# Final layer norm of the expert stage: more homes for the streamed units, including the two raw weight buffers, with a new measuring, loading and storing schedule

A Trainium2 kernel in raw Bass, reviewed for correctness before it was run.

## The reference

~~~python
import numpy as np
import jax
import jax.numpy as jnp
def _softmax(x, axis=-1):
    return jax.nn.softmax(x, axis=axis)
def _gelu(x):
    return jax.nn.gelu(x, approximate=True)
def _silu(x):
    return jax.nn.silu(x)
def _sigmoid(x):
    return jax.nn.sigmoid(x)
def _layernorm(x, axis=-1, eps=1e-05):
    m = jnp.mean(x, axis=axis, keepdims=True)
    v = jnp.var(x, axis=axis, keepdims=True)
    return (x - m) / jnp.sqrt(v + eps)
def _scatter_add(tgt, idx, src, axis=0):
    return tgt.at[idx].add(src)
def _segment_sum(src, seg, n):
    return jax.ops.segment_sum(src, seg, n)
kernel_name = 'mk_seq_postln_d1_jaxref_r2_fc9136'
def setup_inputs(seed: int=0):
    np.random.seed(seed)
    _w = jnp.asarray
    def _L0_attn_setup():
        import jax, jax.numpy as jnp
        import numpy as np
        import math
        D_MODEL = 512
        N_HEADS = 16
        D_HEAD = D_MODEL // N_HEADS
        LSR_RANK = 32
        B, T = (4, 1024)
        key = jax.random.key(seed)
        ks = jax.random.split(key, 11)
        s = 1.0 / math.sqrt(D_MODEL)
        x = jax.random.normal(ks[0], (B, T, D_MODEL), dtype=jnp.float32)
        Wq = jax.random.uniform(ks[1], (D_MODEL, D_MODEL), minval=-s, maxval=s)
        bq = jax.random.uniform(ks[2], (D_MODEL,), minval=-s, maxval=s)
        Wk = jax.random.uniform(ks[3], (D_MODEL, D_MODEL), minval=-s, maxval=s)
        bk = jax.random.uniform(ks[4], (D_MODEL,), minval=-s, maxval=s)
        Wv = jax.random.uniform(ks[5], (D_MODEL, D_MODEL), minval=-s, maxval=s)
        bv = jax.random.uniform(ks[6], (D_MODEL,), minval=-s, maxval=s)
        Wo = jax.random.uniform(ks[7], (D_MODEL, D_MODEL), minval=-s, maxval=s)
        bo = jax.random.uniform(ks[8], (D_MODEL,), minval=-s, maxval=s)
        Wq_lsr = jax.random.normal(ks[9], (N_HEADS, D_HEAD, LSR_RANK)) / math.sqrt(D_HEAD)
        Wk_lsr = jax.random.normal(ks[10], (N_HEADS, D_HEAD, LSR_RANK)) / math.sqrt(D_HEAD)
        return {'x': x, 'Wq': Wq, 'bq': bq, 'Wk': Wk, 'bk': bk, 'Wv': Wv, 'bv': bv, 'Wo': Wo, 'bo': bo, 'Wq_lsr': Wq_lsr, 'Wk_lsr': Wk_lsr}
    _L0_attn_in = _L0_attn_setup()
    def _L0_ffn_setup():
        import jax, jax.numpy as jnp
        import numpy as np
        import math
        B, L, D = (4, 2048, 512)
        F = 2048
        E = 16
        CAP_FACTOR = 1.0
        EPS = 1e-05
        key = jax.random.key(seed)
        ks = jax.random.split(key, 8)
        std = 0.02
        return {'x': jax.random.normal(ks[0], (B, L, D), dtype=jnp.float32), 'norm_weight': jnp.ones((D,), dtype=jnp.float32), 'router_weight': jax.random.normal(ks[1], (E, D), dtype=jnp.float32) * std, 'router_bias': jnp.zeros((E,), dtype=jnp.float32), 'fc1_weight': jax.random.normal(ks[2], (E, F, D), dtype=jnp.float32) * std, 'fc1_bias': jnp.zeros((E, F), dtype=jnp.float32), 'fc2_weight': jax.random.normal(ks[3], (E, D, F), dtype=jnp.float32) * std, 'fc2_bias': jnp.zeros((E, D), dtype=jnp.float32)}
    _L0_ffn_in = _L0_ffn_setup()
    _d = {'L0_attn_x': _L0_attn_in['x'], 'L0_attn_Wq': _L0_attn_in['Wq'], 'L0_attn_bq': _L0_attn_in['bq'], 'L0_attn_Wk': _L0_attn_in['Wk'], 'L0_attn_bk': _L0_attn_in['bk'], 'L0_attn_Wv': _L0_attn_in['Wv'], 'L0_attn_bv': _L0_attn_in['bv'], 'L0_attn_Wo': _L0_attn_in['Wo'], 'L0_attn_bo': _L0_attn_in['bo'], 'L0_attn_Wq_lsr': _L0_attn_in['Wq_lsr'], 'L0_attn_Wk_lsr': _L0_attn_in['Wk_lsr'], 'L0_ffn_norm_weight': _L0_ffn_in['norm_weight'], 'L0_ffn_router_weight': _L0_ffn_in['router_weight'], 'L0_ffn_router_bias': _L0_ffn_in['router_bias'], 'L0_ffn_fc1_weight': _L0_ffn_in['fc1_weight'], 'L0_ffn_fc1_bias': _L0_ffn_in['fc1_bias'], 'L0_ffn_fc2_weight': _L0_ffn_in['fc2_weight'], 'L0_ffn_fc2_bias': _L0_ffn_in['fc2_bias']}
    _x0 = _d['L0_attn_x']
    _d['L0_attn_x'] = jax.random.normal(jax.random.fold_in(jax.random.key(seed), 1), (8, 1024, 512), dtype=_x0.dtype)
    del _x0
    return _d
def reference(L0_attn_x, L0_attn_Wq, L0_attn_bq, L0_attn_Wk, L0_attn_bk, L0_attn_Wv, L0_attn_bv, L0_attn_Wo, L0_attn_bo, L0_attn_Wq_lsr, L0_attn_Wk_lsr, L0_ffn_norm_weight, L0_ffn_router_weight, L0_ffn_router_bias, L0_ffn_fc1_weight, L0_ffn_fc1_bias, L0_ffn_fc2_weight, L0_ffn_fc2_bias):
    def _L0_attn_ref(x, Wq, bq, Wk, bk, Wv, bv, Wo, bo, Wq_lsr, Wk_lsr):
        import jax, jax.numpy as jnp
        import numpy as np
        import math
        D_MODEL = 512
        N_HEADS = 16
        D_HEAD = D_MODEL // N_HEADS
        LSR_RANK = 32
        B, T = (4, 1024)
        Bq, Tq, _ = x.shape
        def split_heads(y):
            return y.reshape(Bq, Tq, N_HEADS, D_HEAD).transpose(0, 2, 1, 3)
        q = split_heads(x @ Wq.T + bq)
        k = split_heads(x @ Wk.T + bk)
        v = split_heads(x @ Wv.T + bv)
        q_lr = jnp.einsum('bhtd,hdr->bhtr', q, Wq_lsr)
        k_lr = jnp.einsum('bhtd,hdr->bhtr', k, Wk_lsr)
        scale = 1.0 / math.sqrt(max(LSR_RANK, 1))
        scores = jnp.einsum('bhir,bhjr->bhij', q_lr, k_lr) * scale
        causal_mask = jnp.triu(jnp.ones((Tq, Tq), dtype=bool), k=1)
        scores = jnp.where(causal_mask, jnp.float32(-jnp.inf), scores)
        attn = jax.nn.softmax(scores, axis=-1)
        y = jnp.einsum('bhij,bhjd->bhid', attn, v)
        y = y.transpose(0, 2, 1, 3).reshape(Bq, Tq, D_MODEL)
        return y @ Wo.T + bo
    def _L0_ffn_ref(x, norm_weight, router_weight, router_bias, fc1_weight, fc1_bias, fc2_weight, fc2_bias):
        import jax, jax.numpy as jnp
        import numpy as np
        import math
        B, L, D = (4, 2048, 512)
        F = 2048
        E = 16
        CAP_FACTOR = 1.0
        EPS = 1e-05
        b, l, d = x.shape
        n_tokens = b * l
        n_experts = router_weight.shape[0]
        capacity = max(1, math.ceil(CAP_FACTOR * n_tokens / n_experts))
        top_k = min(capacity, n_tokens)
        xf = x.reshape(n_tokens, d)
        rms = jnp.sqrt(jnp.mean(xf * xf, axis=-1, keepdims=True) + EPS)
        xn = xf / rms * norm_weight
        logits = xn @ router_weight.T + router_bias
        probs = jax.nn.softmax(logits, axis=-1)
        _, idx = jax.lax.top_k(logits.T, top_k)
        xe = xn[idx]
        h = jnp.einsum('ecd,efd->ecf', xe, fc1_weight) + fc1_bias[:, None, :]
        h = jax.nn.gelu(h, approximate=False)
        y = jnp.einsum('ecf,edf->ecd', h, fc2_weight) + fc2_bias[:, None, :]
        gates = jnp.take_along_axis(probs.T, idx, axis=1)
        flat_idx = idx.reshape(-1)
        contrib = (y * gates[:, :, None]).reshape(-1, d)
        output = jnp.zeros((n_tokens, d), dtype=x.dtype).at[flat_idx].add(contrib)
        gate_sums = jnp.zeros((n_tokens, 1), dtype=x.dtype).at[flat_idx].add(gates.reshape(-1, 1))
        assigned = gate_sums > 0
        output = jnp.where(assigned, output / jnp.where(assigned, gate_sums, 1.0), output)
        return output.reshape(b, l, d)
    x = L0_attn_x
    x = _layernorm(x + _L0_attn_ref(x, L0_attn_Wq, L0_attn_bq, L0_attn_Wk, L0_attn_bk, L0_attn_Wv, L0_attn_bv, L0_attn_Wo, L0_attn_bo, L0_attn_Wq_lsr, L0_attn_Wk_lsr), axis=-1)
    x = _layernorm(x + _L0_ffn_ref(x, L0_ffn_norm_weight, L0_ffn_router_weight, L0_ffn_router_bias, L0_ffn_fc1_weight, L0_ffn_fc1_bias, L0_ffn_fc2_weight, L0_ffn_fc2_bias), axis=-1)
    return x
_drawn_inputs = setup_inputs
def setup_inputs(seed=0):
    import zlib
    import numpy as np
    out = dict(_drawn_inputs(seed))
    spreads = {'L0_ffn_norm_weight': (1.0, 0.2),
     'L0_ffn_router_bias': (0.0, 0.8),
     'L0_ffn_fc1_bias': (0.0, 0.1),
     'L0_ffn_fc2_bias': (0.0, 0.1)}
    factors = {'L0_attn_bq': 34.506, 'L0_attn_bk': 64.0, 'L0_attn_bv': 3.304}
    for name, (base, spread) in spreads.items():
        noise = np.random.default_rng([zlib.crc32(name.encode()), seed]).standard_normal(out[name].shape)
        drawn = base * np.exp(spread * noise) if base else spread * noise
        out[name] = jnp.asarray(drawn.astype(out[name].dtype))
    for name, factor in factors.items():
        out[name] = (out[name] * factor).astype(out[name].dtype)
    return out
~~~

## The kernel before

This version passed the check below.

Parts that the change does not touch are left out, as marked.

~~~python
from contextlib import ExitStack
import numpy as np
import concourse.bass as bass
from concourse import mybir
F32 = mybir.dt.float32
F32R = mybir.dt.float32r
BF16 = mybir.dt.bfloat16
I32 = mybir.dt.int32
U32 = mybir.dt.uint32
ALU = mybir.AluOpType
ACT = mybir.ActivationFunctionType
AX = mybir.AxisListType
P = 128
D = 512
DC = D // P
HEADS = 16
DH = 32
HG = P // DH
GROUPS = HEADS // HG
T = 1024
TT = T // P
HALF = 512
EPS = 1e-5
SCALE = 1.0 / float(np.sqrt(DH))
MASKED = -(2.0 ** 120)
HI, LO = 0, 1
E_N = 16
TABLE = D + E_N
QT = HALF // P
Q_STRIPS = (HI, LO, HI)
K_STRIPS = (HI, HI, LO)
MAX_STRIP = 96
def raw(ap):
    return ap.bitcast(F32)
def plain(eng, semaphore, value, passed):
    eng.wait_ge(semaphore, value)
    eng.sem_inc(passed, 1)
def build_weights(nc, w, scratch, keep):
    with ExitStack() as ctx:
        sb = lambda name, shape, dt=F32: ctx.enter_context(nc.sbuf_tensor(name, shape, dt))
        sem = lambda name: ctx.enter_context(nc.semaphore(name))
# ... lines 42 to 54 left out
        ps_fold = ctx.enter_context(nc.psum_tensor("ps_fold", [P, GROUPS, P], F32))
        ps_wq = ctx.enter_context(nc.psum_tensor("ps_wq", [P, GROUPS, DC * P], F32))
        ps_bias = ctx.enter_context(nc.psum_tensor("ps_bias", [P, HALF], F32))
        ps_bo = ctx.enter_context(nc.psum_tensor("ps_bo", [P, D], F32))
# ... lines 59 to 150 left out
PROB_BUFS = 4
DEN_PIECES = 4
TURN_LAG = 2
RING = 3
SCORE_BANKS = 3
AHEAD = 2
MAX_AFTER = (0, 2, 2, 0, 1, 2, 0, 1, 2, 0, 2, 0, 1, 0, 1, 2, 0, 0, 0, 1,
             0, 3, 1, 0, 1, 1, 1, 0, 1, 0, 2, 1, 1, 0, 1, 1, 1, 1, 1, 1,
             0, 3, 0, 1, 0, 1, 1, 1, 1, 1, 0, 1, 1, 0, 1, 1, 0, 0, 0, 0)
PROJ_AFTER = (47, 49, 50, 50)
JOIN_AFTER = 58
INVERT_AFTER = ((40, 44, 48, 49), (0, 0, 0, 14))
# ... lines 163 to 218 left out
def build_attention(nc, w, x_dram, xT_dram, x1_dram, table, logits_dram, scratch, keep, NB):
    with ExitStack() as ctx:
        sb = lambda name, shape, dt=F32: ctx.enter_context(nc.sbuf_tensor(name, shape, dt))
        ps = lambda name, shape, dt=F32: ctx.enter_context(nc.psum_tensor(name, shape, dt))
        sem = lambda name: ctx.enter_context(nc.semaphore(name))
# ... lines 224 to 273 left out
        N_CONSTS = 5
        STRIPS = 16 * 2 * len(Q_STRIPS)
        steps, maxes = attend_steps(), max_steps()
        NE, NM = len(steps), len(maxes)
# ... lines 278 to 281 left out
        N_DIAG = 2 * sum(diagonal)
        def masked_through(k):
            return 2 * sum(diagonal[:k + 1])
        def slot_of(k, pair):
            return (2 * k + pair + 2) % PROB_BUFS
        assert PROB_BUFS == 4 and (2 * NE) % PROB_BUFS == 0
# ... lines 288 to 312 left out
        def seen_by(b, item, lead=False):
            if lead:
                return lead_seen[item]
            return (last_seen if b == NB - 1 else batch_seen)[item]
        def await_parts(eng, passed, b, g, lead=False):
            _, at, off = scope(b, lead)
            for i in (2, 3):
# ... lines 320 to 326 left out
        def _(sp):
# ... lines 328 to 377 left out
            def store(b, t):
                sp.wait_ge(x1_ready, b * TT + t + 1)
                sp.dma_start(x1_dram[bass.ds(b * T + t * P, P), :], x1[:, t % 2]).then_inc(x1_out[t % 2], 16)
                sp.wait_ge(xn_ready, b * TT + t + 1)
                sp.dma_start(table[bass.ds(b * T + t * P, P), 0:D], xn[:, t % 2]).then_inc(xn_out[t % 2], 16)
# ... lines 383 to 401 left out
        def _(pool):
# ... lines 403 to 416 left out
            def split_x(n, piece):
# ... lines 418 to 427 left out
                if c == DC - 1:
                    ins.then_inc(x_split, 1)
            def mask_probs(b, g, k, pair):
                c0 = steps[k][2]
                s = (b * GROUPS + g) * NE + k
# ... lines 433 to 581 left out
        def _(act):
            def run(b, lead=False):
                order, at, off = scope(b, lead)
                for item in order:
# ... lines 586 to 613 left out
                    elif kind == "maxT":
# ... lines 615 to 618 left out
                        else:
                            act.wait_ge(m_sent, 32 * n)
                        act.activation(mneg[:, HI, :], src[0:HG * TT, 0:P], ACT.Copy, scale=-1.0).then_inc(mneg_hi, 1)
                        act.wait_ge(bank_free[bank], off[bank] + turn + 1)
                        dst = q_ops[:, (item[1] + 1) % 2]
# ... lines 624 to 644 left out
            def exps(b, g, k, h):
# ... lines 646 to 654 left out
                act.activation(probs[:, slot_of(k, h // 2), h % 2, c0:HALF], st[:, (HG * k + h) % SCORE_BANKS, c0:HALF],
                               ACT.Exp, scale=SCALE).then_inc(exp_done, 1)
            act.wait_ge(x_in, 16)
            for c in range(DC):
# ... lines 659 to 753 left out
F_N = 2048
FC = F_N // P
BLK = 4
NBLK = FC // BLK
def build_selection(nc, table, logits_dram, list_dram, NB):
    N = NB * T
    CAP = N // E_N
    ROWS = E_N * NB
    NCH = N // P
    LO_N = 32
    HI_N = max(CAP // LO_N, 1)
    with ExitStack() as ctx:
        sb = lambda name, shape, dt=F32: ctx.enter_context(nc.sbuf_tensor(name, shape, dt))
        ps = lambda name, shape, dt=F32: ctx.enter_context(nc.psum_tensor(name, shape, dt))
        sem = lambda name: ctx.enter_context(nc.semaphore(name))
# ... lines 769 to 836 left out
        BITS = 31
        SEARCHES = 1 + (BITS - 1) // 2
# ... lines 839 to 879 left out
        def _(act):
# ... lines 881 to 883 left out
            def copy_list(it, r):
                act.wait_ge(list_mm, 2 * it + r + 1)
                await_twin(act, joined, it, r)
                act.activation(parts[:, r], ps_list[:, r, 0:LO_N], ACT.Copy).then_inc(list_copied, 1)
            def run(it, last):
                for r in range(2):
                    act.wait_ge(rows_ready, 2 * it + r + 1)
# ... lines 891 to 898 left out
        def _(pe):
# ... lines 900 to 922 left out
            def join_list(it, r):
                await_twin(pe, list_ready, it, r)
                plain(pe, list_copied, 2 * it + r + 1, pe_passed)
                pe.matmul(join_bank[r], join[:], parts[:, r, :],
                          start=True, stop=True).then_inc(joined, 1)
            def run(it, last):
                for r in range(2):
                    e = 2 * it + r
# ... lines 931 to 942 left out
        def _(dve):
# ... lines 944 to 952 left out
            dve.wait_ge(x_in, 16)
            then(dve.tensor_scalar(junk[:], x[:], 0.0, None, ALU.is_ge, ALU.add, accum_out=small[:, 0:1]))
            dve.memset(ones[:], 1.0).then_inc(counted, 1)
            dve.wait_ge(made, 5)
            then(dve.tensor_copy(iota[:], iota_i[:]))
            dve.wait_ge(grouped, 1)
            then(dve.tensor_scalar(small[:, 1:2], ps_cnt[:, 0:1], float(CAP), None, ALU.is_ge))
            then(dve.tensor_scalar(small[:, 2:3], small[:, 1:2], 2.0, -1.0, ALU.mult, ALU.add))
            then(dve.tensor_scalar(small[:, 3:4], small[:, 1:2], float(2 * CAP - N - 1), float(N - CAP + 1),
                                   ALU.mult, ALU.add))
            then(dve.tensor_scalar(xs[:], x[:], small[:, 2:3], None, ALU.mult))
            then(dve.memset(thr[:], 0))
            then(dve.memset(bits[:], 1 << (BITS - 1)))
            def search(i, done):
                dve.tensor_tensor(cand[:], thr[:].to_broadcast([ROWS, 3]), bits[:], ALU.bitwise_or).then_inc(d, 1)
                dve.wait_ge(d, done + 1)
                for j, mark in enumerate((junk, gt, eq)):
                    ins = dve.tensor_scalar(mark[:], xs[:], cand[:, j:j + 1].bitcast(F32), None, ALU.is_ge, ALU.add,
                                            accum_out=counts[:, j:j + 1])
                ins.then_inc(counted, 1)
                dve.tensor_scalar(bits[:], bits[:], 2, None, ALU.logical_shift_right).then_inc(d, 1)
                dve.wait_ge(grouped, i + 2)
                dve.wait_ge(d, done + 2)
                dve.tensor_tensor(keep[:], ps_cnt[:, 5:8], small[:, 3:4].to_broadcast([ROWS, 3]), ALU.is_ge
                                  ).then_inc(d, 1)
                for j in range(3):
                    plain(dve, d, done + 3 + j, passed)
                    dve.copy_predicated(thr[:], keep[:, j:j + 1].bitcast(U32), cand[:, j:j + 1]).then_inc(d, 1)
                dve.wait_ge(d, done + 6)
            PER = 6
            search(0, step[0])
# ... lines 984 to 989 left out
            step[0] = first + SEARCHES * PER
            then(dve.tensor_scalar(small[:, 7:8], thr[:].bitcast(F32), small[:, 2:3], None, ALU.mult))
            then(dve.tensor_scalar(gt[:], x[:], small[:, 7:8], None, ALU.is_gt, ALU.add, accum_out=small[:, 5:6]))
            then(dve.tensor_scalar(eq[:], x[:], small[:, 7:8], None, ALU.is_equal))
            dve.tensor_tensor_scan(scan[:], ones[:], eq[:], 0.0, ALU.mult, ALU.add).then_inc(tallied, 1)
            dve.wait_ge(offset, 1)
# ... lines 996 to 1007 left out
            dve.wait_ge(pos_turned, 1)
            then(dve.tensor_scalar(place[:].rearrange("p e s b -> p b (e s)"), ps_pos[:], -1.0, None, ALU.add))
            places = place[:].rearrange("p e s b -> p e (s b)")
            then(dve.tensor_scalar(row_i[:], places, 5, None, ALU.arith_shift_right))
            then(dve.tensor_scalar(col_i[:], places, LO_N - 1, None, ALU.bitwise_and))
            then(dve.tensor_copy(row[:], row_i[:]))
            then(dve.tensor_copy(col[:], col_i[:]))
# ... lines 1015 to 1024 left out
            def write_list(it, r):
                dve.wait_ge(joined, 2 * it + r + 1)
                dve.wait_ge(list_out[r], 16 * it)
                dve.tensor_copy(lists[:, r], join_bank[r]).then_inc(list_ready, 1)
            def run(it, last):
                for r in range(2):
                    e = 2 * it + r
                    await_twin(dve, list_mm, it, r)
                    dve.tensor_tensor(oh_row[:, r], row[:, bass.ds(e, 1), :].to_broadcast([P, HI_N, NCH]),
                                      iota[:, 0:HI_N, :], ALU.is_equal).then_inc(rows_ready, 1)
                    dve.tensor_tensor(oh_col[:, r], col[:, bass.ds(e, 1), :].to_broadcast([P, LO_N, NCH]),
                                      iota[:], ALU.is_equal)
                    dve.wait_ge(rows_ready, e + 1)
                    dve.tensor_tensor(oh_tok[:, r, 1], oh_row[:, r], cid[:].unsqueeze(1).to_broadcast([P, HI_N, NCH]),
                                      ALU.mult).then_inc(onehots, 1)
                    if e_before(it, r):
                        write_list(it - 1, r)
            each(dve, run)
            for r in range(2):
                write_list(E_N // 2 - 1, r)
Z_BUFS = 5
Z_OWN = 4
FIRST_UNIT_AT = 3
def build_experts(nc, w, table, list_dram, x1_dram, out_dram, NB):
    N = NB * T
    CAP = N // E_N
    CT = CAP // P
    UNITS = N // HALF
    PAIRS = UNITS // 2
    with ExitStack() as ctx:
        sb = lambda name, shape, dt=F32: ctx.enter_context(nc.sbuf_tensor(name, shape, dt))
        ps = lambda name, shape, dt=F32: ctx.enter_context(nc.psum_tensor(name, shape, dt))
        sem = lambda name: ctx.enter_context(nc.semaphore(name))
        idx = sb("m_idx", [P, 2, CT], U32)
        xg = sb("m_rows", [P, 2, CT, TABLE])
        xe = sb("m_tokens_t", [P, 2, 2, DC, CAP], F32R)
        w1 = sb("m_w1_raw", [P, 2, DC, BLK * P])
        w2 = sb("m_w2_raw", [P, 2, BLK, D])
        w1s = sb("m_w1_parts", [P, 2, 2, DC, BLK * P], F32R)
        w2s = sb("m_w2_parts", [P, 2, 2, BLK, D], F32R)
        h = sb("m_hidden", [P, 2, CAP])
        hs = sb("m_hidden_parts", [P, 2, 2, CAP], F32R)
        b1 = sb("m_b1", [P, 2, FC])
        b2 = sb("m_b2", [P, 2, D])
        gates = sb("m_gates", [P, 2, CT])
        out = sb("m_out", [P, CT, D])
        ident = sb("m_ident", [P, P])
        z = sb("f_z", [P, Z_OWN, QT, D])
        stats = sb("f_stats", [P, 2, QT, 6])
        mv = sb("f_mv", [P, UNITS + 1, QT, 2])
        std = sb("f_std", [P, UNITS + 1, QT])
        rstd = sb("f_rstd", [P, UNITS + 1, QT])
        shift = sb("f_shift", [P, UNITS + 1, QT])
        eps = sb("f_eps", [P, 1])
        ps_t = ps("m_ps_t", [P, 2, HALF])
# ... lines 1080 to 1085 left out
        b_in = [sem(f"b_in{r}") for r in range(2)]
        passed = sem("m_passed")
        w_hi, w_lo = sem("w_hi"), sem("w_lo")
        t_full, xe_hi, xe_lo, gate_ready = sem("m_t_full"), sem("xe_hi"), sem("xe_lo"), sem("gate_ready")
        h_full, gelu_done, h_hi, h_lo, fc2_done = sem("h_full"), sem("gelu_done"), sem("h_hi"), sem("h_lo"), sem("fc2_done")
        y_copied, out_ready, scattered, consts, zeroed = (sem("y_copied"), sem("out_ready"), sem("scattered"),
                                                          sem("m_consts"), sem("m_zeroed"))
        z_in = [sem(f"f_in{b}") for b in range(Z_BUFS)]
        z_out = [sem(f"f_out{b}") for b in range(Z_BUFS)]
        stats_ready, mv_ready, std_ready, rstd_ready, shift_ready = (
            sem("f_stats_ready"), sem("f_mv_ready"), sem("f_std_ready"), sem("f_rstd_ready"), sem("f_shift_ready"))
        z_act, z_pool, rows_in, mixed, rows_out = (
            sem("f_z_act"), sem("f_z_pool"), sem("f_rows_in"), sem("f_mixed"), sem("f_rows_out"))
        eps_ready = sem("f_eps_ready")
        block = ctx.enter_context(nc.Block())
        def each_pair(eng, run):
            with eng.Fori(0, E_N // 2 - 1) as it:
                run(it, False)
            run(E_N // 2 - 1, True)
        def has_next(last, r):
            return not (last and r == 1)
        tokens = lambda dram, u: dram[u * HALF:(u + 1) * HALF, :].rearrange("(p t) d -> p t d", p=P)
        rows = xg[:, 1, :, 0:D]
        def unit(u):
            b = u % Z_BUFS
            if b < Z_OWN:
                return z[:, b]
            return xg[:, 0, :, 0:D]
        def unit_use(u):
            return u // Z_BUFS + 1
        TURN_AT = {6: (0, 1), 9: (2, 3)}
        PIECES = 4
        @block.sync
        def _(sp):
            def load_block(e, e_slot_free, blk):
                q = blk % 2
                if e_slot_free is not None:
                    sp.wait_ge(w_lo, e_slot_free)
                sp.dma_start(w1[:, q], w["w1T"][bass.ds(e, 1)].rearrange("a (c p) f -> p (a c) f", p=P)
                             [:, :, blk * BLK * P:(blk + 1) * BLK * P]).then_inc(w1_in[q], 16)
                sp.dma_start(w2[:, q], w["w2T"][bass.ds(e, 1), blk * BLK * P:(blk + 1) * BLK * P, :].rearrange(
                    "a (f p) n -> p (a f) n", p=P)).then_inc(w2_in[q], 16)
            def load_small(e, r):
# ... lines 1129 to 1132 left out
            load_small(0, 0)
            load_block(0, None, 0)
            load_block(0, None, 1)
            def run(it, last):
                for r in range(2):
                    e = 2 * it + r
                    for blk in range(NBLK):
                        if blk == 1 and has_next(last, r):
                            sp.wait_ge(scattered, 16 * CT * e)
                            load_small(e + 1, 1 - r)
                        nb = blk + 2
                        if not has_next(last, r) and blk == 1:
                            for u in range(Z_BUFS):
                                if u == 0:
                                    sp.wait_ge(scattered, 16 * CT * (E_N - 1))
                                load_unit(u)
                        if nb < NBLK:
                            load_block(e, PIECES * (e * NBLK + blk + 1), nb)
                        elif has_next(last, r):
                            load_block(e + 1, PIECES * (e * NBLK + blk + 1), nb - NBLK)
            def load_unit(u):
                sp.dma_start(unit(u), tokens(x1_dram, u)).then_inc(z_in[u % Z_BUFS], 16)
            each_pair(sp, run)
            for u in range(UNITS):
                sp.wait_ge(z_act, u + 1)
                sp.wait_ge(z_pool, u + 1)
                sp.dma_start(tokens(out_dram, u), unit(u)).then_inc(z_out[u % Z_BUFS], 16)
                if u > 0 and u - 1 + Z_BUFS < UNITS:
                    sp.wait_ge(z_out[(u - 1) % Z_BUFS], 16 * unit_use(u - 1))
                    load_unit(u - 1 + Z_BUFS)
            for u in range(UNITS - Z_BUFS, UNITS):
                sp.wait_ge(z_out[u % Z_BUFS], 16 * unit_use(u))
            sp.wait_ge(rows_out, 16 * CT)
        @block.gpsimd
        def _(pool):
            pool.memset(eps[:], EPS).then_inc(eps_ready, 1)
            pool.memset(ident[:], 0.0).then_inc(zeroed, 1)
            pool.wait_ge(zeroed, 1)
            pool.affine_select(out=ident[:], in_=ident[:], compare_op=ALU.not_equal, fill=1.0, base=0,
                               pattern=[[-1, P]], channel_multiplier=1).then_inc(consts, 1)
            def gather(e, r, count):
                plain(pool, idx_in[r], 16 * count, passed)
                for j in range(CT):
                    pool.indirect_dma_start(out=xg[:, r, j, :], out_offset=None, in_=table[:, :],
                                            in_offset=bass.IndirectOffsetOnAxis(ap=idx[:, r, j:j + 1], axis=0)
                                            ).then_inc(gathered[r], 16)
            def run(it, last):
                for r in range(2):
                    e = 2 * it + r
                    if has_next(last, r):
                        pool.wait_ge(xe_lo, DC * e + 1)
                        pool.wait_ge(gate_ready, e)
                        gather(e + 1, 1 - r, it + r + 1)
                    pool.wait_ge(scattered, 16 * CT * e)
                    if not has_next(last, r):
                        finish_all()
                        continue
                    for j in range(CT):
                        plain(pool, out_ready, CT * e + j + 1, passed)
                        pool.indirect_dma_start(out=x1_dram[:, :], out_offset=bass.IndirectOffsetOnAxis(
                            ap=idx[:, r, j:j + 1], axis=0), in_=out[:, j, :], in_offset=None,
                            compute_op=ALU.add).then_inc(scattered, 16)
            def finish_all():
                for j in range(CT):
                    pool.indirect_dma_start(out=rows[:, j, :], out_offset=None, in_=x1_dram[:, :],
                                            in_offset=bass.IndirectOffsetOnAxis(ap=idx[:, 1, j:j + 1], axis=0)
                                            ).then_inc(rows_in, 16)
                for u in range(UNITS):
                    plain(pool, shift_ready, u // 2 + 1, passed)
                    for t in range(QT // 2, QT):
                        ins = pool.tensor_scalar(unit(u)[:, t, :], unit(u)[:, t, :], rstd[:, u, t:t + 1],
                                                 shift[:, u, t:t + 1], ALU.mult, ALU.add)
                    ins.then_inc(z_pool, 1)
                for b in range(Z_BUFS):
                    plain(pool, z_out[b], 16 * ((UNITS - 1 - b) // Z_BUFS + 1), passed)
                for j in range(CT):
                    plain(pool, out_ready, CT * (E_N - 1) + j + 1, passed)
                    pool.indirect_dma_start(out=out_dram[:, :], out_offset=bass.IndirectOffsetOnAxis(
                        ap=idx[:, 1, j:j + 1], axis=0), in_=out[:, j, :], in_offset=None).then_inc(rows_out, 16)
            gather(0, 0, 1)
            each_pair(pool, run)
            pool.wait_ge(rows_out, 16 * CT)
        @block.scalar
        def _(act):
            def split_hi(B, q, piece):
                n = 2 * (piece % 2)
                if piece < 2:
                    act.activation(w1s[:, q, HI, n:n + 2, :], w1[:, q, n:n + 2, :], ACT.Copy).then_inc(w_hi, 1)
                else:
                    act.activation(w2s[:, q, HI, n:n + 2, :], w2[:, q, n:n + 2, :], ACT.Copy).then_inc(w_hi, 1)
            def token_hi(r, c, cc):
                act.wait_ge(t_full, cc + 1)
# ... lines 1225 to 1228 left out
            act.wait_ge(w2_in[0], 16)
            for piece in range(PIECES):
                split_hi(0, 0, piece)
            for c in range(DC):
                token_hi(0, c, c)
            def run(it, last):
                for r in range(2):
                    e = 2 * it + r
                    act.wait_ge(b_in[r], 32 * (it + 1))
                    for f in range(FC):
                        k = e * FC + f
                        blk = f // BLK
                        act.wait_ge(h_full, k + 1)
                        act.wait_ge(h_lo, k)
                        act.activation(h[:, f % 2, :], ps_h[:, f % 2, 0:CAP], ACT.Gelu, bias=b1[:, r, f:f + 1]
                                       ).then_inc(gelu_done, 1)
                        if blk < NBLK - 1 or has_next(last, r):
                            B, q = e * NBLK + blk + 1, (blk + 1) % 2
                            if f % BLK == 0:
                                use = (it * 2 + r) * (NBLK // 2) + (blk + 1) // 2
                                act.wait_ge(w1_in[q], 16 * (use + 1))
                                act.wait_ge(w2_in[q], 16 * (use + 1))
                                act.wait_ge(fc2_done, BLK * (B - 1) + 1)
                            split_hi(B, q, f % BLK)
                        if has_next(last, r) and f in TURN_AT:
                            for c in TURN_AT[f]:
                                token_hi(1 - r, c, DC * (e + 1) + c)
                        if not has_next(last, r):
                            pair, odd = divmod(f - FIRST_UNIT_AT - 2, 2)
                            if pair >= 0 and not odd:
                                root(pair)
                            if pair >= 0 and odd:
                                finish_pair(pair)
            def root(pair):
                act.wait_ge(mv_ready, 2 * pair + 2)
                act.activation(std[:, 2 * pair:2 * pair + 2], mv[:, 2 * pair:2 * pair + 2, :, 1], ACT.Sqrt, bias=eps[:]
                               ).then_inc(std_ready, 1)
            def finish_pair(pair):
                act.wait_ge(shift_ready, pair + 1)
                for u in (2 * pair, 2 * pair + 1):
                    for t in range(QT // 2):
                        ins = act.activation(unit(u)[:, t, :], unit(u)[:, t, :], ACT.Identity,
                                             scale=rstd[:, u, t:t + 1], bias=shift[:, u, t:t + 1])
                    ins.then_inc(z_act, 1)
            act.wait_ge(eps_ready, 1)
            each_pair(act, run)
            done = (FC - FIRST_UNIT_AT - 2) // 2
            for pair in range(done, PAIRS):
                if pair > done or (FC - FIRST_UNIT_AT - 2) % 2 == 0:
                    root(pair)
                finish_pair(pair)
            act.wait_ge(mv_ready, UNITS + 1)
            act.activation(std[:, UNITS], mv[:, UNITS, :, 1], ACT.Sqrt, bias=eps[:]).then_inc(std_ready, 1)
            act.wait_ge(shift_ready, PAIRS + 1)
            for j in range(CT):
                act.activation(out[:, j, :], out[:, j, :], ACT.Identity, scale=rstd[:, UNITS, j:j + 1],
                               bias=shift[:, UNITS, j:j + 1]).then_inc(out_ready, 1)
        @block.vector
        def _(dve):
            def split_lo(q, piece, n_done):
                dve.wait_ge(w_hi, n_done + 1)
                n = 2 * (piece % 2)
                if piece < 2:
                    dve.tensor_tensor(w1s[:, q, LO, n:n + 2, :], w1[:, q, n:n + 2, :], raw(w1s[:, q, HI, n:n + 2, :]),
                                      ALU.subtract).then_inc(w_lo, 1)
                else:
                    dve.tensor_tensor(w2s[:, q, LO, n:n + 2, :], w2[:, q, n:n + 2, :], raw(w2s[:, q, HI, n:n + 2, :]),
                                      ALU.subtract).then_inc(w_lo, 1)
            def token_lo(r, c, cc):
                dve.wait_ge(xe_hi, cc + 1)
                dve.tensor_tensor(xe[:, r, LO, c, :], ps_t[:, c % 2, 0:CAP], raw(xe[:, r, HI, c, :]), ALU.subtract
                                  ).then_inc(xe_lo, 1)
            def read_gates(e, r, count):
                dve.wait_ge(gathered[r], 16 * CT * count)
                dve.tensor_copy(gates[:, r, :], xg[:, r, :, bass.ds(e + D, 1)].rearrange("p j a -> p (j a)")
                                ).then_inc(gate_ready, 1)
            dve.wait_ge(gelu_done, 2)
            dve.memset(h[:], 0.0).then_inc(h_lo, 1)
            dve.memset(gates[:], 0.0).then_inc(xe_lo, 1)
            for piece in range(PIECES):
                split_lo(0, piece, piece)
            for c in range(DC):
                token_lo(0, c, c)
            read_gates(0, 0, 1)
            def run(it, last):
                for r in range(2):
                    e = 2 * it + r
                    for f in range(FC):
                        k = e * FC + f
                        blk = f // BLK
                        dve.wait_ge(gelu_done, k + 3)
                        dve.wait_ge(fc2_done, k)
                        dve.tensor_copy(hs[:, f % 2, HI, :], h[:, f % 2, :]).then_inc(h_hi, 1)
                        dve.wait_ge(h_hi, k + 1)
                        dve.tensor_tensor(hs[:, f % 2, LO, :], h[:, f % 2, :], raw(hs[:, f % 2, HI, :]), ALU.subtract
                                          ).then_inc(h_lo, 1)
                        if blk < NBLK - 1 or has_next(last, r):
                            split_lo((blk + 1) % 2, f % BLK, (e * NBLK + blk + 1) * PIECES + f % BLK)
                        if has_next(last, r) and f in TURN_AT:
                            for c in TURN_AT[f]:
                                token_lo(1 - r, c, DC * (e + 1) + c)
                            if f == max(TURN_AT):
                                read_gates(e + 1, 1 - r, it + r + 1)
                        if not has_next(last, r) and f >= FIRST_UNIT_AT:
                            measure(f - FIRST_UNIT_AT)
                            if f >= FIRST_UNIT_AT + 2 and (f - FIRST_UNIT_AT) % 2 == 0:
                                scale((f - FIRST_UNIT_AT - 2) // 2)
                    if not has_next(last, r):
                        last_rows(e, r)
                        continue
                    dve.wait_ge(fc2_done, FC * (e + 1) + 1)
                    dve.wait_ge(scattered, 16 * CT * e)
                    dve.wait_ge(gate_ready, e + 1)
                    for j in range(CT):
                        dve.tensor_tensor(out[:, j, :], ps_y[:, j, :], b2[:, r, :], ALU.add).then_inc(y_copied, 1)
                    for j in range(CT):
                        dve.wait_ge(y_copied, CT * e + j + 1)
                        dve.tensor_scalar(out[:, j, :], out[:, j, :], gates[:, r, j:j + 1], None, ALU.mult
                                          ).then_inc(out_ready, 1)
            def measure(u):
                dve.wait_ge(z_in[u % Z_BUFS], 16 * unit_use(u))
                for t in range(QT):
                    ins = dve.bn_stats(stats[:, u % 2, t, :], unit(u)[:, t, :])
                ins.then_inc(stats_ready, 1)
                dve.wait_ge(stats_ready, u + 1)
                for t in range(QT):
                    ins = dve.bn_aggr(mv[:, u, t, :], stats[:, u % 2, t, :])
                ins.then_inc(mv_ready, 1)
            def scale(pair, n=2):
                us = slice(2 * pair, 2 * pair + n)
                dve.wait_ge(std_ready, pair + 1)
                dve.reciprocal(rstd[:, us], std[:, us]).then_inc(rstd_ready, 1)
                dve.wait_ge(rstd_ready, pair + 1)
                dve.scalar_tensor_tensor(out=shift[:, us], in0=mv[:, us, :, 0], scalar=-1.0, in1=rstd[:, us],
                                         op0=ALU.mult, op1=ALU.mult).then_inc(shift_ready, 1)
            def last_rows(e, r):
                measured = FC - FIRST_UNIT_AT
                scaled = (measured - 1) // 2
                for u in range(measured, UNITS):
                    measure(u)
                    if u % 2 == 0 and u // 2 - 1 >= scaled:
                        scale(u // 2 - 1)
                dve.wait_ge(fc2_done, FC * (e + 1) + 1)
                dve.wait_ge(scattered, 16 * CT * e)
                dve.wait_ge(gate_ready, e + 1)
                for j in range(CT):
                    dve.tensor_tensor(out[:, j, :], ps_y[:, j, :], b2[:, r, :], ALU.add).then_inc(y_copied, 1)
                    if j == 1:
                        scale(PAIRS - 1)
                dve.wait_ge(rows_in, 16 * CT)
                for j in range(CT):
# ... lines 1380 to 1385 left out
                ins.then_inc(stats_ready, 1)
                dve.wait_ge(stats_ready, UNITS + 1)
                for j in range(CT):
                    ins = dve.bn_aggr(mv[:, UNITS, j, :], stats[:, 0, j, :])
                ins.then_inc(mv_ready, 1)
                scale(PAIRS, 1)
            each_pair(dve, run)
        @block.tensor
        def _(pe):
            def turn(r, c, cc):
                pe.wait_ge(xe_lo, cc)
                for j in range(CT):
                    mm = pe.transpose(ps_t[:, c % 2, j * P:(j + 1) * P], xg[:, r, j, c * P:(c + 1) * P], ident[:])
                mm.then_inc(t_full, 1)
            def product(bank, pairs, first, final):
                for n, (a, b) in enumerate(pairs):
                    mm = pe.matmul(bank, a, b, start=(first and n == 0), stop=(final and n == len(pairs) - 1))
                return mm
            THREE = ((HI, HI), (LO, HI), (HI, LO))
            def fc1(e, r, f):
                k = e * FC + f
                blk, q = f // BLK, (f // BLK) % 2
                cols = slice((f % BLK) * P, (f % BLK + 1) * P)
                if f == 0:
                    pe.wait_ge(xe_lo, DC * (e + 1) + 1)
                if f % BLK == 0:
                    pe.wait_ge(w_lo, PIECES * (e * NBLK + blk) + 2)
                pe.wait_ge(gelu_done, k + 1)
                product(ps_h[:, f % 2, 0:CAP],
                        [(w1s[:, q, a, c, cols], xe[:, r, b, c, :]) for a, b in THREE for c in range(DC)],
                        True, True).then_inc(h_full, 1)
            def fc2(e, r, f):
                k = e * FC + f
                blk, q = f // BLK, (f // BLK) % 2
                if f == 0:
                    pe.wait_ge(y_copied, CT * e)
                if f % BLK == 0:
                    pe.wait_ge(w_lo, PIECES * (e * NBLK + blk) + 4)
                pe.wait_ge(h_lo, k + 2)
                for j in range(CT):
                    mm = product(ps_y[:, j, :],
                                 [(hs[:, f % 2, a, j * P:(j + 1) * P], w2s[:, q, b, f % BLK, :]) for a, b in THREE],
                                 f == 0, f == FC - 1)
                mm.then_inc(fc2_done, 1)
            pe.wait_ge(consts, 1)
            pe.wait_ge(gathered[0], 16 * CT)
            for c in range(DC):
                if c == 0:
                    pe.transpose(ps_t[:, 0, 0:P], ident[:], ident[:]).then_inc(fc2_done, 1)
                turn(0, c, c)
            def run(it, last):
                for r in range(2):
                    e = 2 * it + r
                    for f in range(FC):
                        fc1(e, r, f)
                        if f > 0:
                            fc2(e, r, f - 1)
                        if has_next(last, r) and f in TURN_AT:
                            if f == min(TURN_AT):
                                pe.wait_ge(gathered[1 - r], 16 * CT * (it + r + 1))
                            for c in TURN_AT[f]:
                                turn(1 - r, c, DC * (e + 1) + c)
                    fc2(e, r, FC - 1)
            each_pair(pe, run)
def build_program(nc, x, xT, w, out, NB):
    N = NB * T
    scratch = {"wqk": nc.dram_tensor("scratch_wqk", [GROUPS, P, 4 * DC * P], F32).ap()}
    x1_dram = nc.dram_tensor("scratch_x1", [N, D], F32).ap()
    table = nc.dram_tensor("scratch_table", [N, TABLE], F32).ap()
    logits_dram = nc.dram_tensor("scratch_logits", [E_N, N], F32).ap()
    list_dram = nc.dram_tensor("scratch_lists", [E_N, N // E_N], U32).ap()
    with ExitStack() as ctx:
        sb = lambda name, shape, dt=F32: ctx.enter_context(nc.sbuf_tensor(name, shape, dt))
# ... lines 1459 to 1464 left out
def kernel(**inputs):
# ... lines 1466 to 1469 left out
    B, S, _ = attn("x").shape
# ... lines 1471 to 1482 left out
    w = {k: nc.dram_tensor("in_" + k, arrays["in_" + k].shape, mybir.dt.from_np(arrays["in_" + k].dtype),
                           kind="ExternalInput").ap() for k in layout}
    out = nc.dram_tensor("out_x", (B * S, D), F32, kind="ExternalOutput").ap()
# ... lines 1486 to 1489 left out
~~~

## The change

The final layer norm streams 16 units of 512 tokens through SBUF while the last expert is still computing. The change gives the units nine homes in place of five: the four `z` slots, the free half of `xg`, and the four slots of `w1` and `w2` once their last weight blocks have been split. A table `Z_HOMES` names each unit's home, SP stores and reloads in explicit groups, and one step (`SKIPPED`) of the last expert measures nothing so that reloads can land. More of the norm should then overlap the last expert's matmuls.

~~~diff
--- before.py
+++ after.py
@@ -1041,11 +1041,13 @@
                         write_list(it - 1, r)
             each(dve, run)
             for r in range(2):
                 write_list(E_N // 2 - 1, r)
-Z_BUFS = 5
 Z_OWN = 4
+Z_HOMES = (0, 1, 2, 3, 4, 0, 1, 5, 6, 2, 3, 7, 8, 4, 5, 6)
+Z_BUFS = 9
 FIRST_UNIT_AT = 3
+SKIPPED = 8
 def build_experts(nc, w, table, list_dram, x1_dram, out_dram, NB):
     N = NB * T
     CAP = N // E_N
     CT = CAP // P
@@ -1106,14 +1108,21 @@
             return not (last and r == 1)
         tokens = lambda dram, u: dram[u * HALF:(u + 1) * HALF, :].rearrange("(p t) d -> p t d", p=P)
         rows = xg[:, 1, :, 0:D]
         def unit(u):
-            b = u % Z_BUFS
+            b = Z_HOMES[u]
             if b < Z_OWN:
                 return z[:, b]
-            return xg[:, 0, :, 0:D]
+            if b == Z_OWN:
+                return xg[:, 0, :, 0:D]
+            return (w1, w2)[(b - Z_OWN - 1) % 2][:, (b - Z_OWN - 1) // 2]
         def unit_use(u):
-            return u // Z_BUFS + 1
+            return Z_HOMES[:u + 1].count(Z_HOMES[u])
+        def measured_at(f):
+            if f < FIRST_UNIT_AT or f == SKIPPED:
+                return None
+            return f - FIRST_UNIT_AT - (f > SKIPPED)
+        MEASURED = FC - FIRST_UNIT_AT - 1
         TURN_AT = {6: (0, 1), 9: (2, 3)}
         PIECES = 4
         @block.sync
         def _(sp):
@@ -1141,28 +1150,37 @@
                             sp.wait_ge(scattered, 16 * CT * e)
                             load_small(e + 1, 1 - r)
                         nb = blk + 2
                         if not has_next(last, r) and blk == 1:
-                            for u in range(Z_BUFS):
+                            for u in range(Z_OWN + 1):
                                 if u == 0:
                                     sp.wait_ge(scattered, 16 * CT * (E_N - 1))
                                 load_unit(u)
                         if nb < NBLK:
                             load_block(e, PIECES * (e * NBLK + blk + 1), nb)
                         elif has_next(last, r):
                             load_block(e + 1, PIECES * (e * NBLK + blk + 1), nb - NBLK)
             def load_unit(u):
-                sp.dma_start(unit(u), tokens(x1_dram, u)).then_inc(z_in[u % Z_BUFS], 16)
+                sp.dma_start(unit(u), tokens(x1_dram, u)).then_inc(z_in[Z_HOMES[u]], 16)
             each_pair(sp, run)
-            for u in range(UNITS):
+            def store_unit(u):
                 sp.wait_ge(z_act, u + 1)
                 sp.wait_ge(z_pool, u + 1)
-                sp.dma_start(tokens(out_dram, u), unit(u)).then_inc(z_out[u % Z_BUFS], 16)
-                if u > 0 and u - 1 + Z_BUFS < UNITS:
-                    sp.wait_ge(z_out[(u - 1) % Z_BUFS], 16 * unit_use(u - 1))
-                    load_unit(u - 1 + Z_BUFS)
-            for u in range(UNITS - Z_BUFS, UNITS):
-                sp.wait_ge(z_out[u % Z_BUFS], 16 * unit_use(u))
+                sp.dma_start(tokens(out_dram, u), unit(u)).then_inc(z_out[Z_HOMES[u]], 16)
+            def reload(u):
+                if unit_use(u) > 1:
+                    sp.wait_ge(z_out[Z_HOMES[u]], 16 * (unit_use(u) - 1))
+                elif Z_HOMES[u] > Z_OWN:
+                    sp.wait_ge(w_lo, PIECES * ((E_N - 1) * NBLK + (Z_HOMES[u] - Z_OWN - 1) // 2 + 3))
+                load_unit(u)
+            for stores, loads in (((0, 1), (5, 6, 7, 8)), ((2, 3), (9, 10)), ((4, 5), (11, 12, 13, 14)),
+                                  ((6, 7), (15,)), (range(8, UNITS), ())):
+                for u in stores:
+                    store_unit(u)
+                for u in loads:
+                    reload(u)
+            for b in range(Z_BUFS):
+                sp.wait_ge(z_out[b], 16 * Z_HOMES.count(b))
             sp.wait_ge(rows_out, 16 * CT)
         @block.gpsimd
         def _(pool):
             pool.memset(eps[:], EPS).then_inc(eps_ready, 1)
@@ -1203,9 +1221,9 @@
                         ins = pool.tensor_scalar(unit(u)[:, t, :], unit(u)[:, t, :], rstd[:, u, t:t + 1],
                                                  shift[:, u, t:t + 1], ALU.mult, ALU.add)
                     ins.then_inc(z_pool, 1)
                 for b in range(Z_BUFS):
-                    plain(pool, z_out[b], 16 * ((UNITS - 1 - b) // Z_BUFS + 1), passed)
+                    plain(pool, z_out[b], 16 * Z_HOMES.count(b), passed)
                 for j in range(CT):
                     plain(pool, out_ready, CT * (E_N - 1) + j + 1, passed)
                     pool.indirect_dma_start(out=out_dram[:, :], out_offset=bass.IndirectOffsetOnAxis(
                         ap=idx[:, 1, j:j + 1], axis=0), in_=out[:, j, :], in_offset=None).then_inc(rows_out, 16)
@@ -1253,13 +1271,13 @@
                         if has_next(last, r) and f in TURN_AT:
                             for c in TURN_AT[f]:
                                 token_hi(1 - r, c, DC * (e + 1) + c)
                         if not has_next(last, r):
-                            pair, odd = divmod(f - FIRST_UNIT_AT - 2, 2)
-                            if pair >= 0 and not odd:
-                                root(pair)
-                            if pair >= 0 and odd:
-                                finish_pair(pair)
+                            now, last_f = measured_at(f), measured_at(f - 1)
+                            if now is not None and now % 2 == 0 and now >= 2:
+                                root(now // 2 - 1)
+                            if last_f is not None and last_f % 2 == 0 and last_f >= 2:
+                                finish_pair(last_f // 2 - 1)
             def root(pair):
                 act.wait_ge(mv_ready, 2 * pair + 2)
                 act.activation(std[:, 2 * pair:2 * pair + 2], mv[:, 2 * pair:2 * pair + 2, :, 1], ACT.Sqrt, bias=eps[:]
                                ).then_inc(std_ready, 1)
@@ -1271,11 +1289,12 @@
                                              scale=rstd[:, u, t:t + 1], bias=shift[:, u, t:t + 1])
                     ins.then_inc(z_act, 1)
             act.wait_ge(eps_ready, 1)
             each_pair(act, run)
-            done = (FC - FIRST_UNIT_AT - 2) // 2
-            for pair in range(done, PAIRS):
-                if pair > done or (FC - FIRST_UNIT_AT - 2) % 2 == 0:
+            rooted = (MEASURED - 1) // 2
+            finished = (MEASURED - 2) // 2
+            for pair in range(finished, PAIRS):
+                if pair >= rooted:
                     root(pair)
                 finish_pair(pair)
             act.wait_ge(mv_ready, UNITS + 1)
             act.activation(std[:, UNITS], mv[:, UNITS, :, 1], ACT.Sqrt, bias=eps[:]).then_inc(std_ready, 1)
@@ -1328,12 +1347,13 @@
                             for c in TURN_AT[f]:
                                 token_lo(1 - r, c, DC * (e + 1) + c)
                             if f == max(TURN_AT):
                                 read_gates(e + 1, 1 - r, it + r + 1)
-                        if not has_next(last, r) and f >= FIRST_UNIT_AT:
-                            measure(f - FIRST_UNIT_AT)
-                            if f >= FIRST_UNIT_AT + 2 and (f - FIRST_UNIT_AT) % 2 == 0:
-                                scale((f - FIRST_UNIT_AT - 2) // 2)
+                        if not has_next(last, r) and measured_at(f) is not None:
+                            u = measured_at(f)
+                            measure(u)
+                            if u >= 2 and u % 2 == 0:
+                                scale(u // 2 - 1)
                     if not has_next(last, r):
                         last_rows(e, r)
                         continue
                     dve.wait_ge(fc2_done, FC * (e + 1) + 1)
@@ -1345,9 +1365,9 @@
                         dve.wait_ge(y_copied, CT * e + j + 1)
                         dve.tensor_scalar(out[:, j, :], out[:, j, :], gates[:, r, j:j + 1], None, ALU.mult
                                           ).then_inc(out_ready, 1)
             def measure(u):
-                dve.wait_ge(z_in[u % Z_BUFS], 16 * unit_use(u))
+                dve.wait_ge(z_in[Z_HOMES[u]], 16 * unit_use(u))
                 for t in range(QT):
                     ins = dve.bn_stats(stats[:, u % 2, t, :], unit(u)[:, t, :])
                 ins.then_inc(stats_ready, 1)
                 dve.wait_ge(stats_ready, u + 1)
@@ -1361,11 +1381,10 @@
                 dve.wait_ge(rstd_ready, pair + 1)
                 dve.scalar_tensor_tensor(out=shift[:, us], in0=mv[:, us, :, 0], scalar=-1.0, in1=rstd[:, us],
                                          op0=ALU.mult, op1=ALU.mult).then_inc(shift_ready, 1)
             def last_rows(e, r):
-                measured = FC - FIRST_UNIT_AT
-                scaled = (measured - 1) // 2
-                for u in range(measured, UNITS):
+                scaled = (MEASURED - 1) // 2
+                for u in range(MEASURED, UNITS):
                     measure(u)
                     if u % 2 == 0 and u // 2 - 1 >= scaled:
                         scale(u // 2 - 1)
                 dve.wait_ge(fc2_done, FC * (e + 1) + 1)
~~~

## The check

The check is the build for the chip, then a run in the instruction-level simulator with its race detector on. The run must end, and the outputs must be finite and agree with the reference within bounds. The ways it can end:

A. it passes
B. a data race: two accesses to the same memory (SBUF, PSUM or DRAM) that nothing orders, a PSUM bank conflict among them
C. a semaphore race: a wait that different increments can meet, or an increment or clear that is not ordered with a wait and can change what the wait sees
D. deadlock or hang: instructions wait on each other for ever, whether the build finds the cycle, the simulator stops, or the run times out
E. NaN or inf turns up in an output or on the way
F. wrong values: finite, but they differ from the reference by more than the check allows
G. a read of memory that was never written or still holds another tile's data, or an access out of bounds
H. the build refuses the kernel: no space, an operand or instruction that the hardware rules do not allow, or a check of the builder such as low-precision accumulation
I. the chip stops the program with an error

## The review, before the run

Sizes: N = 8192, so CAP = 512, CT = 4, UNITS = 16, PAIRS = 8. `Z_HOMES` has 16 entries. The homes hold these units:
- 0: {0,5}
- 1: {1,6}
- 2: {2,9}
- 3: {3,10}
- 4: {4,13}
- 5: {7,14}
- 6: {8,15}
- 7: {11}
- 8: {12}

**Weight slots as homes.** Homes 5 and 6 are `w1[:, 0]` and `w2[:, 0]`; homes 7 and 8 are slot 1. Each is [P, 4, 512], which matches a unit. Slot 0 last holds block 62. `reload` waits for `w_lo` at 4·(60+0+3) = 252, which is all four pieces of block 62. Slot 1 waits for 256, which is block 63. DVE's `split_lo` follows ACT's `split_hi` through `w_hi`, so both readers have finished, and PE never reads the raw buffers. Safe.

**Measuring schedule.** `measured_at` maps f = 3..7 to units 0..4 and f = 9..15 to 5..11, so MEASURED = 12. DVE scales pairs 0..4 in the loop. ACT roots pairs 0..4 at f = 5, 7, 10, 12, 14 and finishes them one f later. After the loop `rooted` = `finished` = 5, and `last_rows` has `scaled` = 5. No pair is dropped or done twice. Safe.

**First loads.** Units 0..4 go to homes 0..4 after `scattered` reaches 960, as before. Safe.

**SP order after the loop.** This place deserves the least trust, because SP runs its stream in order and every `reload` of a used home waits for that home's store.
- Stores (0,1), loads (5,6,7,8): 5 and 6 need the stores of units 0 and 1, already issued. 7 and 8 need only `w_lo` 252. Fine.
- Stores (2,3), loads (9,10): these need the stores of units 2 and 3. Fine.
- Stores (4,5), loads (11,12,13,14): 11 and 12 need `w_lo` 256, and 13 needs the store of unit 4. Unit 14 has home 5, and `unit_use(14)` is 2, so SP executes `sp.wait_ge(z_out[Z_HOMES[u]], 16 * (unit_use(u) - 1))` as `z_out[5] >= 16`.

The only earlier use of home 5 is unit 7. `store_unit(7)` belongs to the next group, `((6, 7), (15,))`, behind this wait on the same engine. Nothing else increments `z_out[5]`, since the store of unit 14 itself comes later still. SP therefore waits for a store that it has not yet issued.

The same pattern repeats one group later. Unit 15 has home 6 and waits for unit 8's store, which is only in `range(8, UNITS)`. The group lists would fit units 14 and 15 in homes 0 and 1, whose previous units 5 and 6 are stored just before; the table says 5 and 6.

**Spread of the stall.** DVE measures 12 and 13 and then stops in `measure(14)` on `z_in[5] >= 32`. `scale(6)` never runs, so ACT stops at `root(6)`, which needs `mv_ready` 14 to be followed by 15 and later scales. Pool stops at `shift_ready` for pair 6. No engine can release SP, and the run cannot end.

**Earlier failures.** Unit 5 at f = 9 needs units 0 and 1 finished, which happens at f = 6 on ACT and on Pool. Unit 11 at f = 15 needs pair 2, finished at f = 11. So nothing blocks before `reload(14)`. Each reuse up to there is ordered by `z_out`, and each read by `z_in` or `shift_ready`, or, for SP's stores, by `z_act` and `z_pool`; no race is visible. Each `z_in` and `z_out` belongs to one home, with its uses in sequence. Pool's final waits use `Z_HOMES.count(b)`, matching the stores. No operand shape or dtype is new to an engine, and SBUF does not grow.

**Numerics.** The arithmetic is unchanged.

Chances: A 2%, B 2%, C 1%, D 93%, E 0.5%, F 0.5%, G 0.5%, H 0.5%, I 0%.

Forecast: D

## The result

The version deadlocked.

~~~text
DeadlockException: Deadlock detected!
simulate(): machine quiescent with 29 timeline(s) still parked — deadlock:
  core 0 I-29719: parked on SemWait { wait: SyncWait { sync_type: semaphore, id: 240, ant_name: Some("f_out5"), wait_mode: sem_ge_imm, wait_value: Some(16), wait_reg: None }, receive_overhead_ns: 0 }
  core 0 I-30000: parked on SemWait { wait: SyncWait { sync_type: semaphore, id: 248, ant_name: Some("f_shift_ready"), wait_mode: sem_ge_imm, wait_value: Some(7), wait_reg: None }, receive_overhead_ns: 8 }
  core 0 I-30616: parked on SemWait { wait: SyncWait { sync_type: semaphore, id: 248, ant_name: Some("f_shift_ready"), wait_mode: sem_ge_imm, wait_value: Some(7), wait_reg: None }, receive_overhead_ns: 8 }
  core 0 I-30617: parked on DeviceAcquire { device: Engine { engine: Activation, component: WAIT_STAGE }, role: OTHER, parts: DeviceParts { mask: 65535, mode: 0 } }
  core 0 I-30618: parked on DeviceAcquire { device: Engine { engine: Activation, component: WAIT_STAGE }, role: OTHER, parts: DeviceParts { mask: 65535, mode: 0 } }
  core 0 I-30619: parked on DeviceAcquire { device: Engine { engine: Activation, component: WAIT_STAGE }, role: OTHER, parts: DeviceParts { mask: 65535, mode: 0 } }
  core 0 I-30621: parked on DeviceAcquire { device: Engine { engine: Activation, component: WAIT_STAGE }, role: OTHER, parts: DeviceParts { mask: 65535, mode: 0 } }
  core 0 I-30623: parked on DeviceAcquire { device: Engine { engine: Activation, component: WAIT_STAGE }, role: OTHER, parts: DeviceParts { mask: 65535, mode: 0 } }
  core 0 I-30624: parked on DeviceAcquire { device: Engine { engine: Activation, component: WAIT_STAGE }, role: OTHER, parts: DeviceParts { mask: 65535, mode: 0 } }
  core 0 I-30625: parked on DeviceAcquire { device: Engine { engine: Activation, component: WAIT_STAGE }, role: OTHER, parts: DeviceParts { mask: 65535, mode: 0 } }
  core 0 I-30626: parked on DeviceAcquire { device: Engine { engine: Activation, component: WAIT_STAGE }, role: OTHER, parts: DeviceParts { mask: 65535, mode: 0 } }
  core 0 I-30632: parked on DeviceAcquire { device: Engine { engine: Activation, component: ISSUE_QUEUE }, role: OTHER, parts: DeviceParts { mask: 65535, mode: 0 } }
  core 0 I-31564: parked on SemWait { wait: SyncWait { sync_type: semaphore, id: 231, ant_name: Some("f_in5"), wait_mode: sem_ge_imm, wait_value: Some(32), wait_reg: None }, receive_overhead_ns: 7 }
  core 0 I-31565: parked on DeviceAcquire { device: Engine { engine: DVE, component: WAIT_STAGE
~~~

## The repair

A later version passed the same check. Against the failing version:

~~~diff
--- before.py
+++ after.py
@@ -1166,20 +1166,21 @@
                 sp.wait_ge(z_act, u + 1)
                 sp.wait_ge(z_pool, u + 1)
                 sp.dma_start(tokens(out_dram, u), unit(u)).then_inc(z_out[Z_HOMES[u]], 16)
             def reload(u):
                 if unit_use(u) > 1:
                     sp.wait_ge(z_out[Z_HOMES[u]], 16 * (unit_use(u) - 1))
                 elif Z_HOMES[u] > Z_OWN:
                     sp.wait_ge(w_lo, PIECES * ((E_N - 1) * NBLK + (Z_HOMES[u] - Z_OWN - 1) // 2 + 3))
                 load_unit(u)
-            for stores, loads in (((0, 1), (5, 6, 7, 8)), ((2, 3), (9, 10)), ((4, 5), (11, 12, 13, 14)),
-                                  ((6, 7), (15,)), (range(8, UNITS), ())):
+            for stores, loads in (((0, 1), (5, 6, 7, 8)), ((2, 3), (9, 10)), ((4, 5), (11, 12, 13)),
+                                  ((6, 7), (14,)), ((8, 9), (15,)),
+                                  (range(10, UNITS), ())):
                 for u in stores:
                     store_unit(u)
                 for u in loads:
                     reload(u)
             for b in range(Z_BUFS):
                 sp.wait_ge(z_out[b], 16 * Z_HOMES.count(b))
             sp.wait_ge(rows_out, 16 * CT)
         @block.gpsimd
         def _(pool):
~~~

## Why

**The fault.** It lies in how two parts of the code fit together: the table `Z_HOMES = (0, 1, 2, 3, 4, 0, 1, 5, 6, 2, 3, 7, 8, 4, 5, 6)` and the group list `((4, 5), (11, 12, 13, 14)), ((6, 7), (15,)), (range(8, UNITS), ())`. SP issues each group's stores, then its loads, in list order.

Unit 14 has home 5, and so has unit 7. `unit_use(14)` is therefore 2, and `reload(14)` executes `sp.wait_ge(z_out[Z_HOMES[u]], 16 * (unit_use(u) - 1))` as `z_out[5] >= 16`.

**Waiter and holder.** In SP's code order the waiter, `reload(14)`, is the last load of the third group. The holder, `store_unit(7)`, is in the fourth group, further down the same stream. `z_out[5]` is raised only by stores from home 5, which are those of units 7 and 14, and both come after the wait. SP waits for an instruction that it cannot reach. No other engine is needed to close the cycle.

**The tool's message.**
- `f_out5` with `wait_value: Some(16)` is this wait. The other waits on `z_out[5]`, at the end of SP and in Pool, ask for 16 · 2 = 32.
- `f_in5` at 32 is DVE in `measure(14)`, since 16 · `unit_use(14)` = 32. The load it needs was never issued.
- In `last_rows`, `scale(5)` follows `measure(12)`, and `scale(6)` would follow `measure(14)`. `shift_ready` therefore stays at 6.
- `f_shift_ready` at 7 appears twice. One is Pool at unit 12 (`u // 2 + 1` = 7). The other is ACT in `finish_pair(6)` (`pair + 1` = 7). ACT got past `root(6)`, because the measures of units 12 and 13 had brought `mv_ready` to 14.
- The entries on the Activation `WAIT_STAGE` and `ISSUE_QUEUE`, and on the DVE `WAIT_STAGE`, are later instructions queued behind these.

**A second instance.** Unit 15 has home 6, last used by unit 8. In the failing list `reload(15)` is in the fourth group and `store_unit(8)` in the fifth. The first wait hid it. Moving unit 14 alone would leave this wait in place (not run).

**The repair.** It changes only the group list.
- `((4, 5), (11, 12, 13))` with `((6, 7), (14,))` puts the store of unit 7 ahead of `reload(14)`.
- `((8, 9), (15,))` puts the store of unit 8 ahead of `reload(15)`.
- `(range(10, UNITS), ())` removes units 8 and 9 from the last group, so that each unit is stored once.

The stores still run in ascending order, the order in which ACT and Pool raise `z_act` and `z_pool`. The new order opens no fresh cycle. Storing unit 7 needs pair 3, which DVE scales after `measure(8)`. Storing units 8 and 9 needs pair 4, which it scales after `measure(10)`. Units 8 and 10 are loaded in earlier groups.

This is a cure: every wait in `reload` keeps its value, and the reuse of each home stays guarded. Deleting the wait would have let a load overwrite a unit not yet stored.

`SKIPPED`, `measured_at`, the `w_lo` waits, the scheduling of `root` and `finish_pair`, and the final waits are identical in the failing and the repaired version, and have nothing to do with the fault.

**Not settled.** The tool's list is cut off, so not all 29 parked timelines can be named. Keeping the failing group list and giving units 14 and 15 homes 0 and 1 would also satisfy the SP order by the same count (not run).

## On a chip

Yes: the kernel would hang on a chip too, because SP runs one instruction stream and would wait on `z_out[5]` ahead of the only stores that raise it. This rests on the code and on the Trainium skill: "DMA: Bandwidth & Descriptors" says that semaphore waits are made on the issuing sequencer before a DMA is dispatched, and "Debugging Trainium Hangs" lists unsatisfiable semaphore waits as a cause of hangs. No chip run is shown.

## The review in hindsight

The forecast was right, and so was the cause. The deciding step was to take the loads of each SP group, look up the home's previous unit in `Z_HOMES`, and ask whether that unit's store comes earlier in the stream. Unit 14 against unit 7 failed that test, as did unit 15 against unit 8. The review also predicted the DVE wait `z_in[5] >= 32`, which the tool shows as `f_in5` at 32.

One side statement was wrong: "ACT stops at `root(6)`, which needs `mv_ready` 14 to be followed by 15 and later scales." `root(6)` waits for 2 · 6 + 2 = 14, and the review itself has DVE measuring units 12 and 13, which makes 14. ACT therefore passes `root(6)` and stops in `finish_pair(6)` on `shift_ready` 7, as the tool reports. `act.wait_ge(mv_ready, 2 * pair + 2)` and `act.wait_ge(shift_ready, pair + 1)` show this without a run. The slip does not touch the cause or the letter.

## What to carry to other kernels

When a slot table and a hand-written issue order change together, list for each reuse the slot's previous holder. Where the engine that waits also issues the instruction which frees the slot, check that this instruction stands earlier in its stream than the wait. A wait for a semaphore value that only later instructions of the same engine can bring about is a deadlock by itself; the other parked engines that the message shows here were its followers. After finding one such wait, check the remaining reuses as well, because the first stall can hide the next.
